# A change to a kernel

A Trainium2 kernel in raw Bass. Each change is traced through the code before it is run; then its result is given, and at the end why.

## The inputs

The reference program's inputs, by name, type and shape:

~~~text
x: float32 [1250, 768]
src: int32 [41250]
dst: int32 [41250]
L0_gnn_Wsrc: float32 [2, 768, 768]
L0_gnn_bsrc: float32 [2, 768]
L0_gnn_Wdst: float32 [2, 768, 768]
L0_gnn_bdst: float32 [2, 768]
L0_gnn_attn: float32 [2, 8, 96]
L0_gnn_ln_w: float32 [2, 768]
L0_gnn_ln_b: float32 [2, 768]
L0_gnn_on_w: float32 [768]
L0_gnn_on_b: float32 [768]
L0_mix_W_qkv: float32 [768, 2304]
L0_mix_b_qkv: float32 [2304]
L0_mix_W_out: float32 [768, 768]
L0_mix_b_out: float32 [768]
L0_ffn_in_weight: float32 [384, 768]
L0_ffn_in_bias: float32 [384]
L0_ffn_out_weight: float32 [384, 768]
~~~

## The kernel

This version passes the check below. Parts that the changes do not touch are left out, as marked.

~~~python
from contextlib import ExitStack, contextmanager
import concourse.bass as bass
from concourse import mybir
F32, BF16, I32 = mybir.dt.float32, mybir.dt.bfloat16, mybir.dt.int32
ALU, ACT, AX = mybir.AluOpType, mybir.ActivationFunctionType, mybir.AxisListType
P = 128
N, D, E = 1250, 768, 41250
LAYERS, H = 2, 8
HD = D // H
NT = -(-N // P)
FULL = N // P
LAST = N - FULL * P
# ... lines 13 to 15 left out
HW = HD + 1
QUAD = 4
# ... lines 18 to 20 left out
HH = H // HM
G = 4
ME = G * P
TILE_BITS = 7
UNROLL = 4
S = 32
# ... lines 27 to 30 left out
NM = -(-TILES // G)
# ... lines 32 to 34 left out
SPLIT = 3
SP_ROWS = SPLIT * S
THIRD, THIRD_BITS = 171, 9
BANK = 512
FAR = 1e30
# ... lines 40 to 44 left out
PAIRS = D // P
# ... lines 46 to 50 left out
class Link:
    def __init__(self, engine, sem, at=0):
        self.engine, self.sem, self.at = engine, sem, at
    def __call__(self, instruction):
        self.at = self.at + 1
        instruction.then_inc(self.sem, 1)
        self.engine.wait_ge(self.sem, self.at)
def allocator(nc, ctx):
    def sb(name, shape, dtype=F32):
        return ctx.enter_context(nc.sbuf_tensor(name, shape, dtype))
# ... lines 61 to 64 left out
        sems = [ctx.enter_context(nc.semaphore(name)) for name in names]
# ... lines 66 to 72 left out
    sems = [ctx.enter_context(nc.semaphore(name)) for name in names]
# ... lines 74 to 82 left out
    def __init__(self, sb, name, sems, count=NT):
# ... lines 84 to 90 left out
        self.stats_done, self.order, self.applied = sems
# ... lines 92 to 240 left out
        at = j * NM
# ... lines 242 to 251 left out
        ident=sb("ident", [P, P]),
        iota_p=sb("iota_p", [P, 1]),
        node_of=sb("node_of", [P, 1]),
        split_of=sb("split_of", [P, 1]),
        iota_row=sb("iota_row", [P, P]),
        nodes=sb("nodes", [P, NT, D]),
        head_mask=sb("head_mask", [P, H]),
# ... lines 259 to 263 left out
        block_of=sb("block_of", [1, NM * G], I32),
# ... lines 265 to 272 left out
        local_rows=dram("local_rows", [NM, G, P], BF16),
# ... lines 274 to 276 left out
        table=dram("table", [NT * P, TX]),
# ... lines 278 to 282 left out
SCANS = 4
# ... lines 284 to 286 left out
JOINED, ALONE = ((0, 1), (2, 3)), (4, 5)
LOOPS = (NM - TAIL) // UNROLL
# ... lines 289 to 291 left out
def places_of(nc, engine, places, m, macros, count=NS):
    return nc.values_load_multi_w_load_instructions(places[0:1, bass.ds(m * G, macros * G)], engines=(engine,), min_val=0, max_val=count - 1,
                                                    skip_runtime_bounds_check_because="a count of the blocks before the last one, or a spare one")[1]
def macro(i, k):
    return i * UNROLL + k, k % UNROLL, i + k // UNROLL
AT_SIGNALS = ("cleared", "index_ready", "index_seen", "place_ready", "turned_done", "bent", "heads_done", "scanned", "raised", "dropped",
              "turned_back", "weights_ready", "lined_ready", "spread_ready", "totalled", "added", "firsts", "merge_ready", "merged",
              "merge_seen", "joined")
def attend_signals(nc):
    return [nc.alloc_semaphore("at_" + s) for s in (*AT_SIGNALS, *(f"{s}{b}" for s in ("local_loaded", "flags_loaded", "gathered") for b in range(UNROLL)))]
class Ahead:
    def __init__(self, nc, sb):
# ... lines 304 to 309 stand in the diff
        self.pair_sign, self.sign_mask = sb("ah_pair_sign", [P, KC]), sb("ah_sign_mask", [P, KC, H])
def attend(layer, ahead, sums, table, local_rows, run_flags, src_index, dst_local, first_dst, still_first, block_of, sum_of,
           iota_row, split_of, ident, head_rows, quarter_mask, dst_rows, sems, nc, **_):
    with ExitStack() as ctx:
        def sb(name, shape, dtype=F32):
            return ctx.enter_context(nc.sbuf_tensor(f"{name}_{layer}", shape, dtype))
        def psum(name):
# ... lines 317 to 323 stand in the diff
        right, shifted = sb("at_right", [P, P]), sb("at_shifted", [P, P])
        rise, drop, first_max = sb("at_rise", [P, 1]), sb("at_drop", [P, G * HH]), sb("at_first_max", [P, 1])
# ... lines 326 to 328 left out
        spread = sb("at_spread", [P, G, H, S])
# ... lines 330 to 336 stand in the diff
        total = [psum(f"at_total{b}") for b in range(2)]
        (cleared, index_ready, index_seen, place_ready, turned_done, bent, heads_done, scanned, raised, dropped, turned_back, weights_ready,
         lined_ready, spread_ready, totalled, added, firsts, merge_ready, merged, merge_seen, joined) = sems[0:len(AT_SIGNALS)]
        local_loaded, flags_loaded, gathered = (
# ... lines 341 to 347 left out
        with nc.Block() as block:
            @block.sync
            def _(sp):
                def load_local(m, b):
                    sp.dma_start(place[b][:], local_rows[bass.ds(m, 1)].rearrange("o j e -> o (j e)").broadcast_to([SP_ROWS, ME])).then_inc(local_loaded[b], 16)
                def load_flags(m, b):
                    sp.dma_start(flags[b][:].rearrange("p k e -> p (k e)"),
                                 run_flags[bass.ds(m, 1)].rearrange("o j f -> (o j) f").unsqueeze(1).broadcast_to([G, S, 2 * P])).then_inc(flags_loaded[b], 16)
                def reload(m, b):
                    sp.wait_ge(turned_done, m * KC + KC)
                    load_local(m + UNROLL, b)
# ... lines 359 to 367 stand in the diff
                for m in range((LOOPS - 1) * UNROLL, NM - UNROLL):
                    reload(m, m % UNROLL)
# ... lines 370 to 413 left out
                def slot(turn, head, first=False, fresh=False):
                    if turn:
                        bend(turn[0], turn[1], 0, first)
                        bend(turn[0], turn[1], 1, first)
                    if head:
                        drops(head[0], head[1])
                        weights(head[0])
                    if turn:
                        bend(turn[0], turn[1], 2, first)
                        bend(turn[0], turn[1], 3, first)
                        bend(turn[0], turn[1], 4, first)
                    if head:
                        factors(head[0], head[1])
                    if turn:
                        bend(turn[0], turn[1], 5, first)
# ... lines 429 to 484 left out
                def slot(turn, head, message):
                    if turn:
                        at = places_of(nc, mybir.EngineType.PE, block_of, turn[0], 1)
                    if message:
                        for pair in range(2):
                            messages(message[0], message[1], pair)
                    if head:
                        sum_heads(head[0], head[1])
                    if turn:
                        for c in range(3):
                            turn_chunk(*turn, at, c)
                    if head:
                        turn_back(head[0])
                    if turn:
                        for c in range(3, 5):
                            turn_chunk(*turn, at, c)
                    if head:
                        sum_drops(head[0])
                    if turn:
                        turn_chunk(*turn, at, 5)
# ... lines 505 to 517 left out
            def _(dve):
                def build_place(m, b, round):
                    dve.wait_ge(local_loaded[b], 16 * (round + 1))
                    dve.tensor_scalar(place[b][:], place[b][:], split_of[0:SP_ROWS], None, ALU.is_equal).then_inc(place_ready, 1)
# ... lines 522 to 560 left out
                def slot(head, message, after=None, fresh=False, more=False):
                    if message:
                        at = places_of(nc, mybir.EngineType.DVE, sum_of, message[0], 1, NS + G - 1)
                    if head:
                        line_up(head[0], fresh)
                        join(head[0])
                    if message:
                        for j in range(G):
                            add_total(message[0], message[1], j, at)
                    if more:
                        copy_index(message[0] + UNROLL, message[1])
                    if head:
                        scan_left(*head)
                        scan_right(head[0], head[1])
                        shift(head[0])
                        first_maximum(head[0])
                    if after:
                        build_place(*after)
                    if head:
                        spread_out(head[0], head[1])
                dve.memset(heads[:, 0:P], 0.0).then_inc(cleared, 1)
                dve.memset(left[1][:], -FAR).then_inc(cleared, 1)
                dve.memset(first_max[:], -FAR).then_inc(cleared, 1)
# ... lines 584 to 591 stand in the diff
                    for b in range(UNROLL):
# ... lines 593 to 604 stand in the diff
                    if j == 1:
# ... lines 606 to 609 left out
                    step(dve.tensor_tensor(known[there], reached[there], cont[there], ALU.add))
# ... lines 611 to 629 stand in the diff
CUTS = [(at, min(CUT, NT * P - at)) for at in range(0, NT * P, CUT)]
assert CUT <= BANK
def load_and_mix(keep, x, src, dst, W_qkv, b_qkv, nodes_t, kv, wq, q_bias, wq_loaded, q_bias_loaded, nc, nodes, ident, iota_p, node_of, iota_row,
                 row_valid, head_mask, head_rows, quarter_mask, src_pad, dst_pad, unsorted, **_):
    with ExitStack() as ctx:
        sb = allocator(nc, ctx)
# ... lines 636 to 642 left out
        here, after, falls = sb("mx_here", [EP, ER]), sb("mx_after", [EP, ER]), sb("mx_falls", [EP, ER])
        count, ones = sb("mx_count", [EP, 1]), sb("mx_ones", [EP, P])
        shift = sb("mx_shift", [P, NT])
        turned = ctx.enter_context(nc.psum_tensor("mx_turned", [P, 2 * BANK], F32))
# ... lines 647 to 807 left out
                def tile(t):
                    b = t % 2
                    dve.wait_ge(key_done, t + 1)
                    step(dve.tensor_tensor(key[:].rearrange("p (s d) -> p s d", s=2), key_ps[:, :, 0:HALF],
                                           kv_bias[:, 0:D].rearrange("p (s d) -> p s d", s=2), ALU.add))
                    dve.sem_inc(key_taken, 1)
                    step(dve.tensor_scalar(key_low[:], key[:], 0.0, None, ALU.min))
                    dve.sem_inc(low_ready, 1)
                    dve.wait_ge(value_done, t + 1)
                    for half in range(2):
                        at = D + half * HALF
                        step(dve.tensor_tensor(value[b][:, half * 3:half * 3 + 3, 0:P],
                                               value_ps[:, half, 0:HALF].rearrange("p (a d) -> p a d", a=3),
                                               kv_bias[:, at:at + HALF].rearrange("p (a d) -> p a d", a=3), ALU.add))
                    dve.sem_inc(value_taken, 1)
                    dve.wait_ge(exp_done, t + 1)
                    step(dve.scalar_tensor_tensor(key_phi[b][:], key[:], 0.0, key_low[:], ALU.max, ALU.add))
                    if t == FULL:
                        step(dve.tensor_scalar(key_phi[b][:], key_phi[b][:], row_valid[:, t:t + 1], None, ALU.mult))
                    dve.sem_inc(kv_in, 1)
                    if t:
                        add_kv(t - 1)
# ... lines 830 to 850 left out
ROWS = 4
def mix_queries_out_and_index(keep, ahead, Wsrc, W_qkv, nodes_t, kv, wq, q_bias, wq_loaded, q_bias_loaded, out_loads, x, dst, w_out, out_bias, offset, out_loaded, mixed_t, x_mix, nc, ident, iota_p, node_of, split_of, iota_row, src_index,
                      dst_local, first_dst, still_first, block_of, sum_of, src_pad, dst_pad, local_rows, global_rows, run_flags, block_list, **_):
    with ExitStack() as ctx:
        sb = allocator(nc, ctx)
        room = sb("mx_room", [P, 6 * BANK])
# ... lines 857 to 863 stand in the diff
        start = sb("ix_start", [P, NS + 1])
        first = sb("ix_first", [P, NS + 1])
        split_i = sb("ix_split_i", [P, 1], I32)
        size, size_i, none = sb("ix_size", [P, NS]), sb("ix_size_i", [P, NS], I32), sb("ix_none", [P, NS])
# ... lines 868 to 878 left out
        row, same, near, diff = (sb("ix_" + s, [1, NM, G]) for s in ("row", "same", "near", "diff"))
        spare = sb("ix_spare", [1, G])
        runs = sb("ix_runs", [P, COLS, 2, P], BF16)
# ... lines 882 to 889 stand in the diff
        x_loaded, kept = (keep([f"mx3_{s}{b}" for b in range(ROWS)]) for s in ("x_loaded", "kept"))
        (order, before_made, dst_loaded, counted, summed, base_made, lists_made, stored, listed,
# ... lines 892 to 894 left out
        gathered = nc.alloc_semaphore("ix_gathered")
        with nc.Block() as block:
            @block.sync
            def _(sp):
                sp.dma_start(dst_i[:], dst.rearrange("(p e) -> p e", p=EP)).then_inc(dst_loaded, 16)
                for f in range(2, PAIRS):
                    sp.wait_ge(q_done, (f - 1) * CH)
                    sp.dma_start(wq[f % 2][:], W_qkv[:, f * P:(f + 1) * P].rearrange("(c p) n -> p c n", p=P)).then_inc(wq_loaded[f % 2], 16)
# ... lines 903 to 909 stand in the diff
                sp.wait_ge(before_made, 1)
# ... lines 911 to 928 left out
            def _(pool):
                pool.memset(before[:], -2.0).then_inc(before_made, 1)
                pool.wait_ge(base_made, 1)
                for c in range(COLS):
                    for k, pad in enumerate((src_pad, dst_pad)):
                        pool.indirect_dma_start(rows_i[:, c, k, :], None, pad.rearrange("(e o) -> e o", o=1),
# ... lines 935 to 944 stand in the diff
                    act.dma_start(x_mix[:, t * D:(t + 1) * D], total[b]).then_inc(kept[b], 16)
# ... lines 946 to 949 left out
                for b in range(ROWS):
# ... lines 951 to 961 stand in the diff
                    last.then_inc(done, 1)
                def query_products(k):
                    f, (at, size) = k // CH, CUTS[k % CH]
                    if k % CH == 0:
# ... lines 966 to 971 stand in the diff
                def weigh(k):
                    f, size = k // CH, CUTS[k % CH][1]
                    pe.wait_ge(q_ready, k + 1)
                    if k > 1:
                        pe.wait_ge(out_taken, k - 1)
                    pe.matmul(num_ps[k % 2][:, 0:size], pair_kv[:, f, :], query[k % 2][:, 0:size], start=True, stop=True)
                    pe.matmul(den_ps[k % 2][:, 0:size], pair_sum[:, f, :], query[k % 2][:, 0:size], start=True, stop=True).then_inc(weighed, 1)
                query_products(0)
                pe.wait_ge(pair_ready, 4)
                for k in range(STEPS - 1):
# ... lines 982 to 995 stand in the diff
                    for k, what in enumerate((rows[:, c, 0, :], local[:, c, :])):
                        pe.transpose(ps[:, 1 + k, c * P:(c + 1) * P], what, ident[:]).then_inc(summed, 1)
# ... lines 998 to 1002 left out
                for j in range(G):
                    pe.matmul(ps[j * S:(j + 1) * S, 1, 0:NM], ones[0:1, 0:S], near[:, :, j], start=True, stop=True).then_inc(summed, 1)
                tile(9)
            @block.vector
            def _(dve):
                step, q_step = Link(dve, order), Link(dve, q_order)
# ... lines 1009 to 1016 stand in the diff
                    f, (at, size) = k // CH, CUTS[k % CH]
                    dve.wait_ge(weighed, k + 1)
# ... lines 1019 to 1022 left out
                def add_tile(t):
                    dve.wait_ge(x_loaded[t % ROWS], 16 * (t // ROWS + 1))
                    row = total[t % ROWS]
# ... lines 1026 to 1132 left out
                dve.wait_ge(zeroed, 2)
                for a in range(0, P, MIX_D):
                    own = slice(a, a + MIX_D)
# ... lines 1136 to 1141 stand in the diff
                    dve.wait_ge(q_exp, k + 1)
                    q_step(dve.tensor_tensor(query[k % 2][:, 0:CUTS[k % CH][1]], high[k % 2][:, 0:CUTS[k % CH][1]], low[k % 2][:, 0:CUTS[k % CH][1]], ALU.add))
                    dve.sem_inc(q_ready, 1)
# ... lines 1145 to 1177 left out
        sb = allocator(nc, ctx)
        nodes_t = turned_nodes(sums)
        kv = sb("mx_kv", [P, PAIRS, P + 1])
        wq, q_bias = [sb(f"mx_wq{b}", [P, KC, P]) for b in range(2)], sb("mx_q_bias", [P, PAIRS])
# ... lines 1182 to 1185 left out
        w_out, out_bias, offset = sb("mx_wo", [P, KC, D]), sb("mx_bo", [P, D]), sb("mx_offset", [P, D])
# ... lines 1187 to 1194 left out
        self.parts, self.kinds, self.width = parts, kinds, max(n for _, n in parts)
        self.total, self.centre = (sb(f"{name}_{s}", [P, kinds * NT]) for s in ("total", "centre"))
        shape = [P, len(parts) + kinds - 1, kinds * self.width]
        self.spread, self.rstd = sb(name + "_spread", shape), sb(name + "_rstd", shape)
# ... lines 1199 to 1216 left out
        low, high = here[0] * self.width, here[-1] * self.width + self.parts[turn - here[-1]][1]
        var, work, spread, rstd = self.var[:, low:high], self.work[:, low:high], self.spread[:, turn, low:high], self.rstd[:, turn, low:high]
# ... lines 1219 to 1226 left out
    def __init__(self, nc, sb, psum, name, layer, sums, nodes, ident, ln_w, ln_b, norms, spare_ps=None, spared=0):
        self.spare_ps, self.spared = spare_ps, spared
        self.norms, self.parts = norms, norms.parts
        self.layer, self.sums, self.nodes, self.ident, self.ln_w, self.ln_b = layer, sums, nodes, ident, ln_w, ln_b
        self.gain, self.offset = sb(name + "_gain", [P, D]), sb(name + "_offset", [P, D])
# ... lines 1232 to 1278 left out
    def add(self, dve, t):
        dve.wait_ge(self.exp_done, t + 1)
        dve.wait_ge(self.lifted, t + 1)
        dve.scalar_tensor_tensor(self.nodes[:, t, :], self.bent[t % 2][:], -1.0, self.nodes[:, t, :], ALU.add, ALU.add,
                                 accum_out=self.norms.total_of(t)).then_inc(self.settled, 1)
        dve.wait_ge(self.settled, t + 1)
        dve.tensor_scalar(self.norms.centre_of(t), self.norms.total_of(t), -1.0 / D, None, ALU.mult).then_inc(self.centred, 1)
# ... lines 1286 to 1297 left out
TURNS = len(TURN_PARTS)
# ... lines 1299 to 1305 stand in the diff
        name = f"pr{layer}"
        room = sums[:].rearrange("p s d -> p (s d)")[:, 0:KC * D]
        w_src, bias = ahead.w_src, [sb(f"{name}_b{s}", [P, D]) for s in range(2)]
        if layer:
            w_dst = room.rearrange("p (c n) -> p c n", c=KC)
            node_t = [sb(f"{name}_node_t{b}", [P, KC, P])[:] for b in range(2)]
# ... lines 1312 to 1316 left out
        parts = [sb(f"{name}_parts{b}", [P, SPLIT, D], BF16) for b in range(2)]
        turned = ctx.enter_context(nc.psum_tensor(name + "_turned", [P, 2 * BANK], F32))
        ps = [ctx.enter_context(nc.psum_tensor(f"{name}_ps{b}", [P, 2, BANK], F32)) for b in range(2)]
# ... lines 1320 to 1325 left out
        settle = Settle(nc, sb, moved_ps, f"se{layer}", layer - 1, sums, nodes, ident, ln_w, ln_b, RowNorms(sb, name + "_norms", TURN_PARTS, 1), ps[1], 3) if layer else None
        dst_row = settle.junk if layer else sb(name + "_dst_row", [P, D])
        attn_rows_loaded, attn_turned, ends_loaded, fresh, rest_cleared, sums_cleared = (nc.alloc_semaphore(f"{name}_{s}") for s in (
            "attn_rows_loaded", "attn_turned", "ends_loaded", "fresh", "rest_cleared", "sums_cleared"))
        MOVES = QS * 16
        held = KC * D if layer else NT * D
        flat = sums[:].rearrange("p s d -> p (s d)")
        def buffer(i):
            return node_t[i % len(node_t)]
        with nc.Block() as block:
            @block.gpsimd
            def _(pool):
# ... lines 1338 to 1343 left out
                for j in range(G):
                    quarter, first, last = slice(j * S, (j + 1) * S), 1 + j * NM * P, (j + 1) * NM * P
                    pool.dma_start(ahead.cont_b[quarter], run_flags[0:1, j, 0:1].broadcast_to([S, 1])).then_inc(ends_loaded, 16)
                    for k, at in enumerate((first, last)):
                        pool.dma_start(ahead.ends[quarter, k:k + 1], global_rows[at:at + 1].rearrange("(o e) -> o e", o=1).broadcast_to([S, 1])).then_inc(ends_loaded, 16)
                if settle:
                    pool.wait_ge(settle.moved, NT)
# ... lines 1351 to 1365 stand in the diff
                    sp.dma_start(into, w[layer].rearrange("(c p) n -> p c n", p=P)).then_inc(loaded, 16)
# ... lines 1367 to 1383 left out
                else:
# ... lines 1385 to 1392 stand in the diff
                for b in range(2):
# ... lines 1394 to 1396 left out
            def _(act):
# ... lines 1398 to 1411 stand in the diff
                if settle:
# ... lines 1413 to 1424 left out
                for t in range(NT):
# ... lines 1426 to 1432 stand in the diff
            def _(pe):
# ... lines 1434 to 1442 left out
                def product(i, w, between=None):
# ... lines 1444 to 1449 left out
                    for half in range(2):
                        if half and between:
                            between()
# ... lines 1453 to 1459 stand in the diff
                        for t in coming[1:2]:
                            turn_tile(t)
                        if turn + 1 == TURNS:
                            turn_tile(NT)
                        for t in moving[0:1]:
                            settle.move(pe, t)
# ... lines 1466 to 1488 left out
                    product(NT + t, w_dst)
# ... lines 1490 to 1501 stand in the diff
                    if t > 1:
                        dve.wait_ge(row_stored[t % 2], 16 * (t // 2))
                    add_bias(t, row, bias[0])
                    step(dve.tensor_tensor(prod[:], row[:, 0:D], attn_lin[:], ALU.mult))
# ... lines 1506 to 1518 stand in the diff
                    step(dve.tensor_scalar(size[:], turned_attn, -1.0, None, ALU.mult))
# ... lines 1520 to 1562 left out
                dve.wait_ge(fresh, 1)
                for b in range(UNROLL):
# ... lines 1565 to 1571 stand in the diff
    with ExitStack() as ctx:
        sb = allocator(nc, ctx)
# ... lines 1574 to 1578 left out
        bias = sb("fi_bias", [P, HC])
        shift = sb("fi_shift", [P, NT])
        junk = [sb(f"fi_junk{b}", [P, D]) for b in range(2)]
        node_t = [sb(f"fi_node_t{b}", [P, KC, P]) for b in range(2)]
        hidden = [sb(f"fi_hidden{b}", [P, HC, P]) for b in range(2)]
        turned = ctx.enter_context(nc.psum_tensor("fi_turned", [P, 2 * BANK], F32))
        hidden_ps = [ctx.enter_context(nc.psum_tensor(f"fi_hidden_ps{b}", [P, BANK], F32)) for b in range(2)]
        out_ps = ctx.enter_context(nc.psum_tensor("fi_out_ps", [P, 2, BANK], F32))
# ... lines 1587 to 1594 left out
        settle = Settle(nc, sb, moved_ps, "se", LAYERS - 1, sums, nodes, ident, ln_w, ln_b, norms, out_ps, NT - 2)
        SETTLED, SUMMED, SCALED = range(3)
# ... lines 1597 to 1599 left out
        with nc.Block() as block:
# ... lines 1601 to 1673 left out
            def _(pe):
# ... lines 1675 to 1690 left out
                def put_out(t):
                    pe.wait_ge(hidden_ready, HC * (t + 1))
                    for half in range(2):
                        if t:
                            pe.wait_ge(added, 2 * t + half - 1)
                        for c in range(HC):
                            last = pe.matmul(out_ps[:, half, 0:HALF], hidden[t % 2][:, c, :], w_out[:, c, half * HALF:(half + 1) * HALF],
                                             start=c == 0, stop=c == HC - 1)
                        last.then_inc(out_done, 1)
# ... lines 1700 to 1708 left out
                for turn in range(-2, TURNS):
# ... lines 1710 to 1714 left out
                            turn_weights()
# ... lines 1716 to 1730 stand in the diff
                put_out(NT - 1)
            @block.vector
            def _(dve):
# ... lines 1734 to 1746 left out
                def add(t):
                    dve.wait_ge(node_ready, t + 1)
                    for half in range(2):
                        row = y[:, t, half * HALF:(half + 1) * HALF]
                        dve.wait_ge(out_done, 2 * t + half + 1)
                        dve.tensor_tensor(row, out_ps[:, half, 0:HALF], row, ALU.add).then_inc(added, 1)
                def scale(turn):
# ... lines 1754 to 1760 left out
                    for t in tiles(turn - SCALED)[0:1]:
                        step(dve.tensor_tensor(shift[:, t:t + 2], norms.centre[:, SCALED * NT + t:SCALED * NT + t + 2],
                                               norms.rstd[:, turn, 2 * SCALED:2 * SCALED + 2], ALU.mult))
                        dve.sem_inc(scaled, 1)
                for turn in range(-2, TURNS):
# ... lines 1766 to 1771 stand in the diff
                        settle.close(dve, t, norms.total_of(t, SUMMED))
# ... lines 1773 to 1780 stand in the diff
                        dve.wait_ge(y_loaded[t // 2], 16)
# ... lines 1782 to 1798 left out
def program(nc, x, src, dst, Wsrc, bsrc, Wdst, bdst, attn, ln_w, ln_b, on_w, on_b, W_qkv, b_qkv, W_out, b_out,
            in_weight, in_bias, out_weight, out):
    with ExitStack() as ctx:
        k = persistent(nc, allocator(nc, ctx))
        sums = allocator(nc, ctx)("sums", [P, NS + G - 1, HH * HW])
        sems = attend_signals(nc)
        with ExitStack() as inner, ExitStack() as held:
            ahead, worn = Ahead(nc, allocator(nc, inner)), []
            mix(lambda names: kept_signals(nc, held, worn, names), ahead, sums, Wsrc, x, src, dst, W_qkv, b_qkv, W_out, b_out, on_b, k)
# ... lines 1808 to 1814 stand in the diff
        finish(on_w, in_weight, in_bias, out_weight, out, ln_w, ln_b, sums, **k)
# ... lines 1816 to 1834 left out
~~~

## The check

Each version is built for the chip and then run in the instruction-level simulator with its race detector on. The run must end, and the outputs must be finite and agree with the reference within bounds. A version can fail by a data race, a semaphore race, a deadlock, NaN or inf, wrong values, a read of memory that it has not written, or a refusal by the build. The simulator fills memory that was never written with NaN and refuses most reads of bytes that still belong to an earlier tile. The race detector takes semaphore waits and drains, with what follows from them, as order. Queue order serves between TensorE's matmuls and transposes, except in the row-tile case below; on another engine it does not order a compute instruction's write after an earlier compute instruction's read, whatever the distance. It also counts as data races, when nothing orders them, two engines on one PSUM bank and 32-partition quadrant, reads included; two matmuls from different row tiles of one tiling mode into one bank and quadrant; and two Pool instructions in which different Q7 cores both read or both write the same 16 partitions, the cores being counted from each operand's start partition. A wait on an engine's compute instruction covers its earlier compute instructions. Most reads of SBUF or PSUM bytes last written under another tensor's name are refused, padding included.

## Change 1, to the kernel above

~~~diff
--- before.py
+++ after.py
@@ -304,6 +304,7 @@
         self.room = sb("ah_room", [P, 2 * G * TX])
         self.w_src, self.w_loaded = self.room[:, 0:KC * D].rearrange("p (c n) -> p c n", c=KC), nc.alloc_semaphore("ah_w_loaded")
         self.rows = [self.room[:, b * G * TX:(b + 1) * G * TX].rearrange("p (j x) -> p j x", j=G) for b in range(2)]
+        self.place = [sb(f"ah_place{b}", [SP_ROWS, ME], BF16) for b in range(2)]
         self.index = [sb(f"ah_index{b}", [P, G], I32) for b in range(UNROLL)]
         self.attn_rows, self.attn_size, self.attn_sign = sb("ah_attn_rows", [KC, P]), sb("ah_attn_size", [P, KC]), sb("ah_attn_sign", [P, KC])
         self.cont_b, self.ends = sb("ah_cont_b", [P, 1], BF16), sb("ah_ends", [P, 2])
@@ -317,7 +318,7 @@
             return ctx.enter_context(nc.psum_tensor(f"{name}_{layer}", [P, BANK], F32))
         rows = [*ahead.rows, *(sb(f"at_rows{b}", [P, G, TX])[:] for b in range(2, UNROLL))]
         index, attn_size, pair_sign, sign_mask = ahead.index, ahead.attn_size, ahead.pair_sign, ahead.sign_mask
-        place = [sb(f"at_place{b}", [SP_ROWS, ME], BF16) for b in range(UNROLL)]
+        place = [*ahead.place, *(sb(f"at_place{b}", [SP_ROWS, ME], BF16) for b in range(2, UNROLL))]
         relu = [sb(f"at_relu{c}", [P, ME]) for c in range(KC)]
         flags = [sb(f"at_flags{b}", [P, 2, P], BF16) for b in range(UNROLL)]
         left = [sb(f"at_left{b}", [P, P]) for b in range(2)]
@@ -330,7 +331,7 @@
         reached, known, apart = sb("at_reached", [P, 1]), sb("at_known", [P, 1]), sb("at_apart", [P, 1])
         cont, single, cont_b, ends = sb("at_cont", [P, 1]), sb("at_single", [P, 1]), ahead.cont_b, ahead.ends
         gap, merge = sb("at_gap", [P, 2, G * HH]), sb("at_merge", [P, G, 2, HH])
-        scaled = [spread[:].rearrange("p j h d -> p (j h d)")[:, k * HW:(k + 1) * HW] for k in range(HH)]
+        scaled = [[spread[:].rearrange("p j h d -> p (j h d)")[:, (j * HH + k) * HW:(j * HH + k + 1) * HW] for k in range(HH)] for j in range(G - 1)]
         turned = [psum(f"at_turned{c}") for c in range(BANKS)]
         heads = psum("at_heads")
         back = psum("at_back")
@@ -359,9 +360,9 @@
                     sp.wait_ge(scanned, m * SCANS + (SCANS + 2))
                     load_flags(m + UNROLL, b)
                 for b in range(UNROLL):
-                    load_local(b, b)
-                for b in range(UNROLL):
                     load_flags(b, b)
+                    if b > 1:
+                        load_local(b, b)
                 with sp.Fori(0, LOOPS - 1) as i:
                     for b in range(UNROLL):
                         reload(i * UNROLL + b, b)
@@ -584,8 +585,11 @@
                 dve.wait_ge(cleared, 3)
                 dve.sem_inc(scanned, SCANS)
                 dve.sem_inc(raised, 1)
-                for m in range(2):
-                    build_place(*macro(0, m))
+                step = Link(dve, firsts)
+                step(dve.memset(known[:], 0.0))
+                step(dve.tensor_copy(cont[:], cont_b[:]))
+                step(dve.tensor_tensor(single[:], ends[:, 0:1], ends[:, 1:2], ALU.not_equal))
+                step(dve.tensor_scalar(single[:], single[:], -FAR, None, ALU.mult))
                 slot(None, None, macro(0, 2))
                 slot(macro(0, 0), None, None, fresh=True)
                 with dve.Fori(0, LOOPS) as i:
@@ -593,12 +597,7 @@
                         slot(macro(i, b + 1), macro(i, b), macro(i, b + 3), more=True)
                 slot(macro(LOOPS, 1), macro(LOOPS, 0))
                 slot(macro(LOOPS, 2), macro(LOOPS, 1))
-                slot(None, macro(LOOPS, 2))
-                step = Link(dve, firsts)
-                step(dve.memset(known[:], 0.0))
-                step(dve.tensor_copy(cont[:], cont_b[:]))
-                step(dve.tensor_tensor(single[:], ends[:, 0:1], ends[:, 1:2], ALU.not_equal))
-                step(dve.tensor_scalar(single[:], single[:], -FAR, None, ALU.mult))
+                dve.wait_ge(scanned, NM * SCANS + SCANS)
                 carry = left[(NM - 1) % 2]
                 for j in range(1, G):
                     here, there = slice((j - 1) * S, j * S), slice(j * S, (j + 1) * S)
@@ -611,19 +610,22 @@
                 step(dve.tensor_tensor(apart[:], known[:], first_max[:], ALU.subtract))
                 step(dve.tensor_scalar(gap[:].rearrange("p s k -> p (s k)"), quarter_mask[:].rearrange("p s k -> p (s k)"), apart[:], 0.0, ALU.mult, ALU.max))
                 dve.sem_inc(merge_ready, 1)
+                slot(None, macro(LOOPS, 2))
+                at = places_of(nc, mybir.EngineType.DVE, block_of, 0, 1)
                 dve.wait_ge(merge_seen, G - 1)
                 dve.wait_ge(added, NM * ADDS + ADDS)
-                at = places_of(nc, mybir.EngineType.DVE, block_of, 0, 1)
                 for j in range(1, G):
                     spare = sums[:, NS + j - 1, :].rearrange("p (k d) -> p k d", k=HH)
+                    for k in range(HH):
+                        dve.tensor_scalar(scaled[j - 1][k], spare[:, k], merge[:, j, 0, k:k + 1], None, ALU.mult).then_inc(firsts, 1)
+                step.at += HH * (G - 1)
+                for j in range(1, G):
                     into = sums[:, bass.ds(at[j], 1), :].rearrange("p o (k d) -> p (o k) d", k=HH)
+                    dve.wait_ge(firsts, step.at)
                     for k in range(HH):
-                        dve.tensor_scalar(scaled[k], spare[:, k], merge[:, j, 0, k:k + 1], None, ALU.mult).then_inc(firsts, 1)
-                    dve.wait_ge(firsts, step.at + HH)
-                    for k in range(HH):
-                        dve.scalar_tensor_tensor(into[:, k], into[:, k], merge[:, j, 1, k:k + 1], scaled[k], ALU.mult, ALU.add).then_inc(firsts, 1)
-                    step.at += 2 * HH
-                    dve.wait_ge(firsts, step.at)
+                        dve.scalar_tensor_tensor(into[:, k], into[:, k], merge[:, j, 1, k:k + 1], scaled[j - 1][k], ALU.mult, ALU.add).then_inc(firsts, 1)
+                    step.at += HH
+                dve.wait_ge(firsts, step.at)
 PARTS = ((0, 3), (3, 3), (6, 4))
 W_KV = 2 * D
 CUT = -(-NT * P // 3)
@@ -857,7 +859,7 @@
         total = [room[:, b * D:(b + 1) * D] for b in range(ROWS)]
         low, high, query = ([room[:, (2 * k + b) * BANK:(2 * k + b + 1) * BANK] for b in range(2)] for k in range(3))
         pair_kv, pair_sum = sb("mx_pair_kv", [P, PAIRS, P]), sb("mx_pair_sum", [P, PAIRS, P])
-        den = sb("mx_den", [P, BANK])
+        den, minus_bias = sb("mx_den", [P, BANK]), sb("mx_minus_bias", [P, PAIRS])
         before = sb("ix_before", [1, 1])
         dst_i, dst_f, junk = sb("ix_dst_i", [EP, ER], I32), sb("ix_dst_f", [EP, ER]), sb("ix_junk", [EP, ER])
         count, ones = sb("ix_count", [EP, NS]), sb("ix_ones", [EP, P])
@@ -882,8 +884,8 @@
         banks = ctx.enter_context(nc.psum_tensor("mx_banks", [P, 8, BANK], F32))
         q_ps, num_ps, den_ps = ([banks[:, 2 * k + b, :] for b in range(2)] for k in range(3))
         out_ps, ps = [banks[:, 6:8, :], banks[:, 0:2, :]], banks[:, 2:5, :]
-        zeroed, pair_ready, q_done, q_low, q_exp, q_ready, weighed, q_taken, out_taken, q_order = keep(["mx2_" + s for s in (
-            "zeroed", "pair_ready", "q_done", "q_low", "q_exp", "q_ready", "weighed", "q_taken", "out_taken", "order")])
+        zeroed, pair_ready, q_done, q_low, q_exp, q_ready, weighed, q_taken, out_taken, q_order, bias_turned = keep(["mx2_" + s for s in (
+            "zeroed", "pair_ready", "q_done", "q_low", "q_exp", "q_ready", "weighed", "q_taken", "out_taken", "order", "bias_turned")])
         CH = len(CUTS)
         STEPS = PAIRS * CH
         done, summed_up = keep(["mx3_" + s for s in ("done", "summed_up")])
@@ -903,7 +905,7 @@
                     if f == 2:
                         for to, what, loaded in out_loads:
                             sp.dma_start(to, what).then_inc(loaded, 16)
-                sp.wait_ge(out_taken, STEPS)
+                sp.wait_ge(weighed, STEPS)
                 for t in range(ROWS):
                     sp.dma_start(total[t], x[t * P:(t + 1) * P, :]).then_inc(x_loaded[t], 16)
                 sp.dma_start(ahead.w_src, Wsrc[0].rearrange("(c p) n -> p c n", p=P)).then_inc(ahead.w_loaded, 16)
@@ -935,10 +937,15 @@
                                                 bass.IndirectOffsetOnAxis(base_i[:, c:c + 1], 0)).then_inc(gathered, 16)
             @block.scalar
             def _(act):
+                act.wait_ge(bias_turned, 1)
                 for k in range(STEPS):
-                    size = CUTS[k % CH][1]
+                    f, size = k // CH, CUTS[k % CH][1]
+                    act.wait_ge(q_done, k + 1)
+                    if k > 1:
+                        act.wait_ge(q_ready, k - 1)
+                    act.activation(low[k % 2][:, 0:size], q_ps[k % 2][:, 0:size], ACT.Relu, bias=minus_bias[:, f:f + 1], scale=-1.0).then_inc(q_low, 1)
                     act.wait_ge(q_low, k + 1)
-                    act.activation(low[k % 2][:, 0:size], low[k % 2][:, 0:size], ACT.Exp).then_inc(q_exp, 1)
+                    act.activation(low[k % 2][:, 0:size], low[k % 2][:, 0:size], ACT.Exp, scale=-1.0).then_inc(q_exp, 1)
                 for t in range(NT):
                     b, to = t % ROWS, t + ROWS
                     act.wait_ge(summed_up, t + 1)
@@ -951,11 +958,13 @@
                     act.wait_ge(kept[b], 16 * len(range(b, NT, ROWS)))
             @block.tensor
             def _(pe):
-                def tile(t):
+                def tile(t, between=None):
                     pe.wait_ge(out_taken, STEPS - CH + ((t + 1) * P - 1) // CUT + 1)
                     if t > 1:
                         pe.wait_ge(summed_up, t - 1)
                     for half in range(2):
+                        if half and between:
+                            between()
                         for c in range(KC):
                             last = pe.matmul(out_ps[t % 2][:, half, 0:HALF], mixed_t[:, c, t * P:(t + 1) * P], w_out[:, c, half * HALF:(half + 1) * HALF],
                                              start=c == 0, stop=c == KC - 1)
@@ -966,6 +975,7 @@
                         pe.wait_ge(wq_loaded[f % 2], 16 * (f // 2 + 1))
                     if k > 1:
                         pe.wait_ge(q_taken, k - 1)
+                        pe.wait_ge(q_low, k - 1)
                     for c in range(KC):
                         last = pe.matmul(q_ps[k % 2][:, 0:size], wq[f % 2][:, c, :], nodes_t[:, c, at:at + size], start=c == 0, stop=c == KC - 1)
                     last.then_inc(q_done, 1)
@@ -982,14 +992,14 @@
                     query_products(k + 1)
                     weigh(k)
                 pe.wait_ge(out_loaded, 48)
-                tile(0)
-                weigh(STEPS - 1)
+                tile(0, lambda: weigh(STEPS - 1))
                 pe.wait_ge(q_taken, STEPS)
-                for t in range(1, 4):
+                pe.wait_ge(q_low, STEPS)
+                for t in range(1, 5):
                     tile(t)
                 pe.wait_ge(counted, 1)
                 pe.matmul(ps[:, 0, 0:NS], ones[:], count[:], start=True, stop=True).then_inc(summed, 1)
-                for t in range(4, 7):
+                for t in range(5, 7):
                     tile(t)
                 pe.wait_ge(cols_ready, 2)
                 for c in range(COLS):
@@ -1009,8 +1019,6 @@
                 def clip(k):
                     f, size = k // CH, CUTS[k % CH][1]
                     dve.wait_ge(q_done, k + 1)
-                    q_step(dve.tensor_scalar(low[k % 2][:, 0:size], q_ps[k % 2][:, 0:size], q_bias[:, f:f + 1], 0.0, ALU.add, ALU.min))
-                    dve.sem_inc(q_low, 1)
                     q_step(dve.tensor_scalar(high[k % 2][:, 0:size], q_ps[k % 2][:, 0:size], q_bias[:, f:f + 1], 0.0, ALU.add, ALU.max))
                     dve.sem_inc(q_taken, 1)
                 def divide(k):
@@ -1136,6 +1144,7 @@
                     dve.tensor_copy(pair_kv[own, :, a:a + MIX_D], kv[own, :, a:a + MIX_D]).then_inc(pair_ready, 1)
                     dve.tensor_copy(pair_sum[own, :, a:a + MIX_D], kv[own, :, P:P + 1].broadcast_to([MIX_D, PAIRS, MIX_D])).then_inc(pair_ready, 1)
                 dve.wait_ge(q_bias_loaded, 16)
+                dve.tensor_scalar(minus_bias[:], q_bias[:], -1.0, None, ALU.mult).then_inc(bias_turned, 1)
                 clip(0)
                 prepare()
                 for k in range(STEPS):
@@ -1299,7 +1308,9 @@
 assert sum(n for _, n in TURN_PARTS) == NT
 def turned_in(turn):
     return range(TURN_PARTS[turn][0], sum(TURN_PARTS[turn])) if 0 <= turn < TURNS else ()
-def turnover(layer, ahead, Wsrc, bsrc, Wdst, bdst, attn, ln_w, ln_b, sums, dst_rows, worn, index_ready, gathered, nc, ident, nodes, table, head_mask,
+def heads_half(ap, half):
+    return ap.rearrange("p (g x) -> p g x", x=H * QUAD)[:, :, half * H * QUAD // 2:(half + 1) * H * QUAD // 2]
+def turnover(layer, ahead, Wsrc, bsrc, Wdst, bdst, attn, ln_w, ln_b, sums, dst_rows, worn, index_ready, place_ready, local_loaded, gathered, nc, ident, split_of, local_rows, nodes, table, head_mask,
              src_index, run_flags, global_rows, **_):
     with ExitStack() as ctx:
         sb = allocator(nc, ctx)
@@ -1351,15 +1362,20 @@
                 pool.memset(flat[:, held:], 0.0).then_inc(rest_cleared, 1)
                 for b in range(2):
                     pool.wait_ge(row_stored[b], 16 * NT // 2)
-                pool.wait_ge(product_done, NT)
+                pool.wait_ge(product_done, 2 * NT)
                 pool.wait_ge(index_ready, UNROLL)
                 for b in range(2):
                     for j in range(G):
                         pool.sem_inc(rest_cleared, 1)
                         pool.indirect_dma_start(ahead.rows[b][:, j, :], None, table,
                                                 bass.IndirectOffsetOnAxis(ahead.index[b][:, j:j + 1], 0)).then_inc(gathered[b], 16)
-                pool.wait_ge(product_done, 2 * NT)
-                pool.memset(flat[:, 0:held], 0.0).then_inc(sums_cleared, 1)
+                if settle:
+                    pool.wait_ge(product_done, 4 * NT)
+                    pool.memset(flat[:, 0:held], 0.0).then_inc(sums_cleared, 1)
+                else:
+                    for t in range(NT):
+                        pool.wait_ge(product_done, 2 * (NT + t + 1))
+                        pool.memset(node_t[t], 0.0).then_inc(sums_cleared, 1)
             @block.sync
             def _(sp):
                 def load_w(into, w, loaded):
@@ -1385,8 +1401,11 @@
                     load_w(w_dst, Wdst, dst_w_loaded)
                     for t in range(NT):
                         store(t)
+                sp.wait_ge(fresh, 1)
+                for b in range(2):
+                    sp.dma_start(ahead.place[b][:], local_rows[b:b + 1].rearrange("o j e -> o (j e)").broadcast_to([SP_ROWS, ME])).then_inc(local_loaded[b], 16)
                 for t in range(NT):
-                    sp.wait_ge(split_done, SPLIT * t + SPLIT)
+                    sp.wait_ge(split_done, 2 * (SPLIT * t + SPLIT))
                     for q in range(QS if t + 1 < NT else QS // 2):
                         sp.dma_start(dst_rows[:, t + q * NT, :], parts[t % 2][q * S:(q + 1) * S, :, :]).then_inc(parts_moved[t % 2], 16)
                 sp.wait_ge(ends_loaded, 16 * 3 * G)
@@ -1398,14 +1417,15 @@
                 def copy_turned(i):
                     act.wait_ge(turned_done, i + 1)
                     if i >= len(node_t):
-                        act.wait_ge(product_done, i - len(node_t) + 1)
+                        act.wait_ge(product_done, 2 * (i - len(node_t) + 1))
                     act.activation(buffer(i), turned[:, 0:D].rearrange("p (c n) -> p c n", c=KC), ACT.Copy).then_inc(node_t_ready, 1)
                 def split(t):
                     if t > 1:
                         act.wait_ge(parts_moved[t % 2], MOVES * (t // 2))
                     for s in range(SPLIT):
-                        act.wait_ge(split_ready, SPLIT * t + s + 1)
-                        act.activation(parts[t % 2][:, s, :], dst_row[:], ACT.Copy).then_inc(split_done, 1)
+                        for half in range(2):
+                            act.wait_ge(split_ready, 2 * (SPLIT * t + s) + half + 1)
+                            act.activation(heads_half(parts[t % 2][:, s, :], half), heads_half(dst_row[:], half), ACT.Copy).then_inc(split_done, 1)
                 def scale_attn():
                     act.wait_ge(attn_loaded, 16)
                     act.activation(by_head(attn_lin[:]), prod[:].rearrange("p (h g r) -> p h g r", h=H, r=QUAD), ACT.Copy, scale=SLOPE).then_inc(attn_ready, 1)
@@ -1426,7 +1446,7 @@
                     if settle and t + 1 < NT:
                         copy_turned(NT + t + 1)
                     split(t)
-                act.wait_ge(split_done, SPLIT * NT)
+                act.wait_ge(split_done, 2 * SPLIT * NT)
                 for q in range(QS // 2, QS):
                     act.dma_start(dst_rows[:, NT - 1 + q * NT, :], parts[(NT - 1) % 2][q * S:(q + 1) * S, :, :]).then_inc(parts_moved[(NT - 1) % 2], 16)
             @block.tensor
@@ -1453,7 +1473,7 @@
                         for c in range(KC):
                             last = pe.matmul(ps[i % 2][:, half, 0:HALF], buffer(i)[:, c, :], w[:, c, half * HALF:(half + 1) * HALF],
                                              start=c == 0, stop=c == KC - 1)
-                    last.then_inc(product_done, 1)
+                        last.then_inc(product_done, 1)
                 def first_pass(turn):
                     coming, moving = turned_in(turn), turned_in(turn + 2)
                     def between():
@@ -1490,12 +1510,14 @@
             @block.vector
             def _(dve):
                 step, settling = Link(dve, order), Link(dve, settle.order) if settle else None
-                def add_bias(i, row, offset):
-                    dve.wait_ge(product_done, i + 1)
+                def add_bias(i, row, offset, ready=()):
                     for half in range(2):
                         heads = slice(half * H // 2, (half + 1) * H // 2)
+                        dve.wait_ge(product_done, 2 * i + half + 1)
                         step(dve.tensor_tensor(by_head(row[:, 0:D])[:, heads], ps[i % 2][:, half, 0:HALF].rearrange("p (h g r) -> p h g r", h=H // 2, r=QUAD),
                                                offset[:, half * HALF:(half + 1) * HALF].rearrange("p (h g r) -> p h g r", h=H // 2, r=QUAD), ALU.add))
+                        for signal in ready:
+                            dve.sem_inc(signal, 1)
                     dve.sem_inc(product_taken, 1)
                 def source(t):
                     row = src_row[t % 2]
@@ -1506,13 +1528,14 @@
                     step(dve.tensor_reduce(row[:, D + 1::QUAD], by_head(prod[:]), AX.XY, ALU.add))
                     dve.sem_inc(row_ready, 1)
                 def destination(t):
-                    add_bias(NT + t, dst_row, bias[1])
-                    dve.sem_inc(split_ready, 1)
+                    add_bias(NT + t, dst_row, bias[1], (split_ready,))
                     for s in range(SPLIT - 1):
-                        dve.wait_ge(split_done, SPLIT * t + s + 1)
-                        step(dve.tensor_tensor(dst_row[:], dst_row[:], parts[t % 2][:, s, :], ALU.subtract))
-                        dve.sem_inc(split_ready, 1)
-                    dve.wait_ge(split_done, SPLIT * t + SPLIT)
+                        for half in range(2):
+                            dve.wait_ge(split_done, 2 * (SPLIT * t + s) + half + 1)
+                            rest = heads_half(dst_row[:], half)
+                            step(dve.tensor_tensor(rest, rest, heads_half(parts[t % 2][:, s, :], half), ALU.subtract))
+                            dve.sem_inc(split_ready, 1)
+                    dve.wait_ge(split_done, 2 * (SPLIT * t + SPLIT))
                 def turn_attn():
                     size, sign, turned_attn = ahead.attn_size, ahead.attn_sign, moved_ps[:, 0, 0:KC]
                     dve.wait_ge(attn_turned, 1)
@@ -1565,7 +1588,11 @@
                     dve.tensor_copy(ahead.index[b][:], rows_of(src_index, b)).then_inc(index_ready, 1)
                 destination(1)
                 turn_attn()
-                for t in range(2, NT):
+                destination(2)
+                for b in range(2):
+                    dve.wait_ge(local_loaded[b], 16)
+                    dve.tensor_scalar(ahead.place[b][:], ahead.place[b][:], split_of[0:SP_ROWS], None, ALU.is_equal).then_inc(place_ready, 1)
+                for t in range(3, NT):
                     destination(t)
 LAST_PARTS = tuple((t, 2) for t in range(0, NT, 2))
 def finish(on_w, in_weight, in_bias, out_weight, out, ln_w, ln_b, sums, nc, ident, nodes, x_mix, **_):
@@ -1716,15 +1743,15 @@
                     else:
                         one, two = tiles(turn - SCALED)
                         turn_node(one)
+                        if turn == SCALED:
+                            pe.wait_ge(w_out_loaded, 32)
+                        else:
+                            put_out(one - 1)
                         turn_node(two)
                         hide(one)
                         for t in moving[0:1]:
                             settle.move(pe, t)
-                        if turn == SCALED:
-                            pe.wait_ge(w_out_loaded, 32)
                         hide(two)
-                        if one:
-                            put_out(one - 1)
                         for t in moving[1:2]:
                             settle.move(pe, t)
                         put_out(one)
@@ -1766,6 +1793,8 @@
                     closing, summing, done = tiles(turn), tiles(turn - SUMMED), tiles(turn - SCALED - 1)
                     if turn == 0:
                         dve.wait_ge(settle.loaded, 32)
+                    for t in done[0:1]:
+                        add(t)
                     for t in closing[0:1]:
                         settle.shrink(dve, t)
                         settle.shrink(dve, t + 1)
@@ -1773,8 +1802,6 @@
                         settle.close(dve, t + 1, norms.total_of(t + 1, SUMMED))
                         centre_h(t)
                         centre_h(t + 1)
-                    for t in done[0:1]:
-                        add(t)
                     if turn == SUMMED:
                         dve.wait_ge(gain_loaded, 16)
                     for t in summing[0:1]:
@@ -1808,7 +1835,8 @@
             dst_rows = inner.enter_context(nc.sbuf_tensor("dst_rows", [SP_ROWS, NS, D], BF16, side="right"))
             for layer in range(LAYERS):
                 turnover(layer, ahead, Wsrc, bsrc, Wdst, bdst, attn, ln_w, ln_b, sums, dst_rows, worn=sems[0:-UNROLL] if layer else worn,
-                         index_ready=sems[AT_SIGNALS.index("index_ready")], gathered=sems[-UNROLL:], **k)
+                         index_ready=sems[AT_SIGNALS.index("index_ready")], place_ready=sems[AT_SIGNALS.index("place_ready")],
+                         local_loaded=sems[len(AT_SIGNALS):len(AT_SIGNALS) + 2], gathered=sems[-UNROLL:], **k)
                 if layer == 0:
                     held.close()
                 attend(layer, ahead, sums, dst_rows=dst_rows, sems=sems, **k)
~~~

### Trace

1. Hunks, in order.
 - `Ahead.place`: two new SBUF buffers [96, 512] BF16. `attend` takes its first two places from them.
 - `scaled`: now (G-1) x HH views inside `spread`.
 - attend sync: `load_local` only for b > 1.
 - attend vector: the first `firsts` steps move to the front, the last `slot(None, macro(LOOPS, 2))` moves behind `merge_ready`, and a wait on `scanned` is added. The final merge is regrouped.
 - mix: `minus_bias`, signal `bias_turned`; sync waits `weighed` instead of `out_taken` before loading x.
 - mix scalar: reads `q_ps` with Relu into `low`, signals `q_low`, then Exp with scale -1.
 - mix tensor: `tile` takes `between`; extra `q_low` waits; the `counted` matmul comes after tile 4.
 - mix vector: `clip` loses the `low` instruction; `minus_bias` is written.
 - turnover: `heads_half`, `product_done` per half, `split_ready`/`split_done` per half, per-tile memsets in layer 0, and `place` built early.
 - finish: `put_out` and `add` move earlier.
 - program: passes `place_ready` and `local_loaded`.

2. Place buffers. Sync waits `fresh`, loads both, and each `local_loaded[b]` gets 16. The slice `sems[21:23]` is `local_loaded0` and `local_loaded1`, since AT_SIGNALS has 21 names. Vector waits 16, compares in place and increments `place_ready` twice. In attend, m = 4 has round 1 and waits `local_loaded[0]` >= 32; `reload(0, 0)` supplies the second 16. Macros 2 and 3 use buffers loaded in attend. Does a cleared semaphore race with these? Vector has its own `dve.wait_ge(fresh, 1)` before `destination(1)`, and sync waits too. The clearing lines are left out; on the printed lines the new users stand behind the same signal as `index_ready`.

3. `scaled`. HW = 96 + 1 = 97, and `spread` holds 4 * 8 * 32 = 1024 floats a partition. HM is left out; 128 partitions over S = 32 and two message pairs suggest HH = 2. Then the end is 3 * 2 * 97 = 582, which fits. The six scalings write disjoint views. `step.at` rises by 6 and the first accumulation waits for it; after two instructions it rises by 2, and the next j waits for that. Equal blocks `at[j]` are therefore serialised. The views overlay `spread`, which the tensor engine reads; `dve.wait_ge(added, NM * ADDS + ADDS)` stands before the writes.

4. Merge order. The new `scanned` wait of NM * SCANS + SCANS equals the initial SCANS plus SCANS a macro. `apart` reads `first_max` after several Link waits on later vector instructions, and a wait on an instruction covers earlier ones. Could the merge matmuls now write a PSUM bank that the last `add_total` reads? Those lines are left out, so nothing is concluded.

5. Mix, scalar arithmetic. `Relu(-q - b)` is -min(q + b, 0), and Exp with scale -1 gives exp(min(q + b, 0)). The Trainium skill's ScalarE page gives `func(scale * in + bias)`, so the values agree. `minus_bias` [P, 6] is written before `bias_turned`, which scalar waits for. Overwriting `low[k % 2]` waits `q_ready` >= k - 1, the consumption of step k - 2.

6. Mix, who reads `q_ps`. Scalar:
 `act.wait_ge(q_done, k + 1)`, then `act.activation(low[k % 2][:, 0:size], q_ps[k % 2][:, 0:size], ACT.Relu, ...)`.
 Vector, in `clip(k)`:
 `dve.wait_ge(q_done, k + 1)`, then `q_step(dve.tensor_scalar(high[k % 2][:, 0:size], q_ps[k % 2][:, 0:size], ...))`.
 Is anything between the two reads? Take k = 0. CUT = 427, so both read columns 0 to 426 of `banks[:, 0, :]`, all 128 partitions, PSUM bank 0. Scalar needs `bias_turned` >= 1 and `q_done` >= 1. Vector issues the `minus_bias` instruction and then `clip(0)`, which needs `q_done` >= 1 only. Neither waits for the other: `clip` does not wait `q_low`, and scalar does not wait `q_taken`. The whole of `clip` is printed, and `clip(0)` follows the `minus_bias` line directly.

7. Do later trips differ? For k = 2, scalar waits `q_done` >= 3 and `q_ready` >= 1. The latter speaks of `query[0]` of step 0, so it says nothing of `high` of step 2. For k = 17 it waits `q_ready` >= 16, the steps through 15. The tensor waits `q_taken, k - 1` and `q_low, k - 1` protect the bank from the next product but order no reader against the other. At k = 0 the pair is certainly unordered.

8. Does a pair of reads matter? The Trainium skill's PSUM page states that ScalarE and VectorE reading one bank and 32-partition quadrant together raises `PSUM_COLLISION`, reads against reads included. The check counts this as a data race in so many words. The same data and quadrants are touched, so disjoint columns do not enter.

9. Rest of mix. x lands in `room`, 4 * 768 = 3072 floats, all of `low`, `high` and `query`. `weighed` >= STEPS means the last query has been read, and `low` and `high` were consumed before `q_ready`. `tile(0)` uses banks 6 and 7, so the `weigh` between its halves touches other banks. `tile(4)` waits `out_taken` >= 18 - 3 + 639 // 427 + 1 = 17, covering step 16, the last user of bank 2, before the `counted` matmul writes it. `tile(1)` writes banks 0 and 1 after `q_taken` and `q_low` reach STEPS.

10. Turnover halves. `product_done` is 2 a product; vector waits 2i + half + 1, pool 2NT and 4NT, scalar 2(i - len + 1). The halves lie in separate banks of `ps[i % 2]`, so vector reads bank 0 while the tensor engine fills bank 1. `split_ready` gets 2 + 4 = 6 a tile, and scalar waits 6t + 2s + half + 1; for t = 9 the last wait is 60. `heads_half` takes 16 of each 32 elements, four heads of QUAD, matching `by_head` halves; scalar and vector are then on disjoint bytes of `dst_row`. Layer 0 memset of `node_t[t]` waits 2(NT + t + 1), after its last product. Any waiter of `sums_cleared` is left out.

11. Finish. `put_out(one - 1)` now precedes `turn_node(two)`, and vector's `add` of the earlier turn comes first in its turn. The helper lines that would set their counts are partly left out; no contradiction appears in the printed ones.

12. Weighing. The risks in steps 4, 10 and 11 rest on unseen lines. Step 6 rests on printed lines alone and is met in the first query step of the mix, before any turnover or attend code. The forecast is a data race: the scalar Relu and the vector `high` both read `q_ps[0]`, bank 0, with only `q_done` before each.

Verdict before the run: it fails with a data race (chance of passing: 4 in 100).

### Result

The version failed with a data race.

~~~text
PsumBankConflict: PSUM bank conflict (core 0): Activation READ(mx_banks) and the earlier DVE READ(mx_banks) both use PSUM bank 0, partitions 0-31, and nothing orders them: the earlier instruction is DVE instruction #166 and engine Activation is only synchronized with DVE instructions through #165.
Prior Instruction I-2124 : DVE TensorScalarPtr wait:S[mx2_q_done]>=1 out=[dt.float32@mx_room_set+1024:[[3072, 128], [1, 427]]] in=[dt.float32@mx_banks_set:[[4096, 128], [1, 427]], dt.float32@mx_q_bias_set:[[6, 128], [1, 1]], 0] op0=AluOpType.add reverse0=False op1=AluOpType.max reverse1=False apply_transpose=False is_tensor_scalar_addr=False is_scalar_tensor_tensor=False is_tensor_tensor_scan=False negate_second_output=False  update:S[mx2_order]++1
Current Instruction I-1613 : ACT Activation wait:S[mx2_q_done]>=1 out=[dt.float32@mx_room_set:[[3072, 128], [1, 427]]] in=[dt.float32@mx_banks_set:[[4096, 128], [1, 427]], dt.float32@mx_minus_bias_set:[[6, 128], [1, 1]], -1, 0] func=ActivationFunctionType.Relu  update:S[mx2_q_low]++1
~~~

## Trying a fix

Step 6 found this fault: DVE instruction #166 is the high read in clip(0), the current Activation is the Relu of k = 0, and #165 is the minus_bias instruction. The scalar engine must wait for q_taken, as its old q_low wait already followed clip.

~~~diff
--- before.py
+++ after.py
@@ -942,4 +942,5 @@
                     f, size = k // CH, CUTS[k % CH][1]
                     act.wait_ge(q_done, k + 1)
+                    act.wait_ge(q_taken, k + 1)
                     if k > 1:
                         act.wait_ge(q_ready, k - 1)
~~~

clip(k) raises q_taken only after its linked read has finished, so each Relu follows that read; the next product on the bank waits for both counts. No cycle should arise, because the scalar step k waited for clip(k) through q_low before the change. The remaining risk is a hidden second fault: the moved counted matmul, the early place loads, the regrouped merge or the order in finish, whose helper lines are partly left out. Chance of passing: 77 in 100.

The patched version passed the check.

The pass confirms that the wait on `q_taken` closes the reported pair and that no second fault shows in the simulator's check; the patched version was not run on a chip. The patch cures the fault: it orders each Relu behind vector's finished read, and gives up the overlap of the two reads, which the bank rule forbids. With it, `act.wait_ge(q_done, k + 1)` adds no order. The try said that scalar's old `q_low` wait followed `clip`: it followed only the `low` instruction, since `q_low` was raised before the `high` instruction. So the wait for the whole of `clip(k)` is new; `clip(k)` itself waits only for `q_done` and its own `q_step` link, and the pass shows that no cycle arises. A wait on `q_low` in `clip`, before its read, is another possible place; part of the vector loop is left out. No other hunk was tested alone.

## Why change 1 failed

The deciding rule is the check's: two engines on one PSUM bank and 32-partition quadrant, reads included. The Trainium skill's PSUM page agrees. Before the change only vector made `low` and `high` from `q_ps`, and scalar worked on `low` in SBUF, so the vector queue was the bank's only reader.

A chip could return wrong data: the PSUM page reports ScalarE-read against VectorE-read raising `PSUM_COLLISION` and returning mostly wrong data when they overlap. This kernel on a chip: not run.

The trace in hindsight. The forecast was right. Step 6 decided it, with step 8 supplying the rule. The value HH = 2 in step 3 was inferred, since HM is left out. Steps 2, 4, 10 and 11 left points open on unprinted lines. The failing run stops in the mix and settles none of them; the pass of the patched version, whose difference is one wait in the mix's query steps, settles them for the simulator's check, not for a chip. The trace named no second fault, and none showed.

To carry over. When an elementwise step on a PSUM result is moved from VectorE to ScalarE while another step still reads that bank and 32-partition quadrant on VectorE, check that one reader is ordered after the other's completion; a shared wait on the producing matmul does not order them, and two reads can collide.
